# Attention and expert stages joined in one engine block with semaphore hand-over, a second PSUM home for the last batch's scores, and a widened down-projection matmul

A Trainium2 kernel in raw Bass, reviewed for correctness before it was run.

## The reference

~~~python
import numpy as np
import jax
import jax.numpy as jnp
def _softmax(x, axis=-1):
    return jax.nn.softmax(x, axis=axis)
def _gelu(x):
    return jax.nn.gelu(x, approximate=True)
def _silu(x):
    return jax.nn.silu(x)
def _sigmoid(x):
    return jax.nn.sigmoid(x)
def _layernorm(x, axis=-1, eps=1e-05):
    m = jnp.mean(x, axis=axis, keepdims=True)
    v = jnp.var(x, axis=axis, keepdims=True)
    return (x - m) / jnp.sqrt(v + eps)
def _scatter_add(tgt, idx, src, axis=0):
    return tgt.at[idx].add(src)
def _segment_sum(src, seg, n):
    return jax.ops.segment_sum(src, seg, n)
kernel_name = 'mk_flamingo_gated_d1_seqx_r4_aeed24'
def setup_inputs(seed: int=0):
    np.random.seed(seed)
    _w = jnp.asarray
    def _rec_inputs():
        import jax
        import jax.numpy as jnp
        _rk = jax.random.key(seed)
        x = -0.0002928 + 1 * jax.random.normal(jax.random.fold_in(_rk, 1), (16, 256, 256), jnp.float32)
        _lenS = 256 - jax.random.randint(jax.random.fold_in(_rk, 7), (16,), 0, max(1, 256 // 4) + 1, jnp.int32)
        _lenS2 = 256 - jax.random.randint(jax.random.fold_in(_rk, 8), (16,), 0, max(1, 256 // 4) + 1, jnp.int32)
        _ctx_1024P = jax.random.normal(jax.random.fold_in(_rk, 11), (16, 16, 256), jnp.float32)
        _ctx_1024c = jax.random.dirichlet(jax.random.fold_in(_rk, 511), 0.3 * jnp.ones((16,), jnp.float32), (16, 256))
        _ctx_1024t = jnp.einsum('bsk,bkd->bsd', _ctx_1024c, _ctx_1024P)
        _ctx_1024t = _ctx_1024t * jax.lax.rsqrt(jnp.mean(jnp.square(_ctx_1024t)) + 1e-12) * 0.953939
        ctx_1024 = -1.39393e-06 + 0.999914 * (_ctx_1024t + 0.3 * jax.random.normal(jax.random.fold_in(_rk, 611), (16, 256, 256), jnp.float32))
        _g = jax.random.normal(jax.random.fold_in(_rk, 9001), (2, 1), jnp.float32)
        _g = jnp.sign(_g) * jnp.maximum(jnp.abs(_g), 1.0) + (_g == 0) * 1.0
        g_xattn = _g[0]
        g_ffn = _g[1]
        return (x, ctx_1024, g_xattn, g_ffn)
    x, ctx_1024, g_xattn, g_ffn = _rec_inputs()
    def _L0_xattn_setup():
        import jax, jax.numpy as jnp
        import numpy as np
        D_MODEL = 256
        N_HEADS = 16
        D_K = D_MODEL // N_HEADS
        key = jax.random.key(seed)
        ks = jax.random.split(key, 11)
        B, S = (2, 512)
        scale = 0.02
        inp = {'q': jax.random.normal(ks[0], (B, S, D_MODEL), jnp.float32), 'k': jax.random.normal(ks[1], (B, S, D_MODEL), jnp.float32), 'v': jax.random.normal(ks[2], (B, S, D_MODEL), jnp.float32), 'w_q': jax.random.normal(ks[3], (D_MODEL, D_MODEL), jnp.float32) * scale, 'b_q': jnp.zeros((D_MODEL,), jnp.float32), 'w_k': jax.random.normal(ks[4], (D_MODEL, D_MODEL), jnp.float32) * scale, 'b_k': jnp.zeros((D_MODEL,), jnp.float32), 'w_v': jax.random.normal(ks[5], (D_MODEL, D_MODEL), jnp.float32) * scale, 'b_v': jnp.zeros((D_MODEL,), jnp.float32), 'w_o': jax.random.normal(ks[6], (D_MODEL, D_MODEL), jnp.float32) * scale, 'b_o': jnp.zeros((D_MODEL,), jnp.float32)}
        return inp
    _L0_xattn_all = _L0_xattn_setup()
    _L0_xattn_in = {k: v for k, v in _L0_xattn_all.items() if k in ('w_q', 'b_q', 'w_k', 'b_k', 'w_v', 'b_v', 'w_o', 'b_o')}
    del _L0_xattn_all
    def _L0_ffn_setup():
        import jax, jax.numpy as jnp
        import numpy as np
        E, K = (8, 2)
        key = jax.random.key(seed)
        ks = jax.random.split(key, 5)
        B, S, H, I = (2, 256, 256, 1024)
        scale_h = 1.0 / np.sqrt(H)
        scale_i = 1.0 / np.sqrt(I)
        return {'hidden_states': jax.random.normal(ks[0], (B, S, H), jnp.float32), 'conf_w': jax.random.normal(ks[1], (E, H), jnp.float32) * 0.1 * scale_h, 'conf_b': jnp.zeros((E,), jnp.float32), 'gate_w': jax.random.normal(ks[2], (E, I, H), jnp.float32) * scale_h, 'up_w': jax.random.normal(ks[3], (E, I, H), jnp.float32) * scale_h, 'down_w': jax.random.normal(ks[4], (E, H, I), jnp.float32) * scale_i, 'wealth': jnp.ones((E,), jnp.float32)}
    _L0_ffn_all = _L0_ffn_setup()
    _L0_ffn_in = {k: v for k, v in _L0_ffn_all.items() if k in ('conf_w', 'conf_b', 'gate_w', 'up_w', 'down_w', 'wealth')}
    del _L0_ffn_all
    return {'x': x, 'ctx_1024': ctx_1024, 'g_xattn': g_xattn, 'g_ffn': g_ffn, 'L0_xattn_w_q': _L0_xattn_in['w_q'], 'L0_xattn_b_q': _L0_xattn_in['b_q'], 'L0_xattn_w_k': _L0_xattn_in['w_k'], 'L0_xattn_b_k': _L0_xattn_in['b_k'], 'L0_xattn_w_v': _L0_xattn_in['w_v'], 'L0_xattn_b_v': _L0_xattn_in['b_v'], 'L0_xattn_w_o': _L0_xattn_in['w_o'], 'L0_xattn_b_o': _L0_xattn_in['b_o'], 'L0_ffn_conf_w': _L0_ffn_in['conf_w'], 'L0_ffn_conf_b': _L0_ffn_in['conf_b'], 'L0_ffn_gate_w': _L0_ffn_in['gate_w'], 'L0_ffn_up_w': _L0_ffn_in['up_w'], 'L0_ffn_down_w': _L0_ffn_in['down_w'], 'L0_ffn_wealth': _L0_ffn_in['wealth']}
def reference(x, ctx_1024, g_xattn, g_ffn, L0_xattn_w_q, L0_xattn_b_q, L0_xattn_w_k, L0_xattn_b_k, L0_xattn_w_v, L0_xattn_b_v, L0_xattn_w_o, L0_xattn_b_o, L0_ffn_conf_w, L0_ffn_conf_b, L0_ffn_gate_w, L0_ffn_up_w, L0_ffn_down_w, L0_ffn_wealth):
    import jax
    import jax.numpy as jnp
    def _L0_xattn_ref(q, k, v, w_q, b_q, w_k, b_k, w_v, b_v, w_o, b_o):
        import jax, jax.numpy as jnp
        import numpy as np
        D_MODEL = 256
        N_HEADS = 16
        D_K = D_MODEL // N_HEADS
        B, S, _ = q.shape
        def proj(x, w, b):
            return (x @ w.T + b).reshape(B, S, N_HEADS, D_K).transpose(0, 2, 1, 3)
        qh = proj(q, w_q, b_q)
        kh = proj(k, w_k, b_k)
        vh = proj(v, w_v, b_v)
        scores = jnp.einsum('bhqd,bhkd->bhqk', qh, kh) / jnp.sqrt(jnp.asarray(D_K, jnp.float32))
        attn = jax.nn.softmax(scores, axis=-1)
        out = jnp.einsum('bhqk,bhkd->bhqd', attn, vh)
        out = out.transpose(0, 2, 1, 3).reshape(B, S, D_MODEL)
        return out @ w_o.T + b_o
    def _L0_ffn_ref(hidden_states, conf_w, conf_b, gate_w, up_w, down_w, wealth):
        import jax, jax.numpy as jnp
        import numpy as np
        E, K = (8, 2)
        x = hidden_states
        confidences = jax.nn.sigmoid(jnp.einsum('bsh,eh->bse', x, conf_w) + conf_b)
        bids = confidences * wealth
        top_bids, selected_experts = jax.lax.top_k(bids, K)
        sorted_bids = -jnp.sort(-bids, axis=-1)
        payments = jnp.broadcast_to(sorted_bids[..., K:K + 1], top_bids.shape)
        routing_weights = jax.nn.softmax(top_bids, axis=-1)
        combine = jnp.sum(jax.nn.one_hot(selected_experts, E, dtype=x.dtype) * routing_weights[..., None], axis=2)
        def ffn(gw, uw, dw):
            g = jnp.einsum('bsh,ih->bsi', x, gw)
            u = jnp.einsum('bsh,ih->bsi', x, uw)
            return jnp.einsum('bsi,hi->bsh', jax.nn.silu(g) * u, dw)
        expert_out = jax.vmap(ffn)(gate_w, up_w, down_w)
        output = jnp.einsum('ebsh,bse->bsh', expert_out, combine)
        return output
    x = x + jnp.tanh(g_xattn[0]) * _L0_xattn_ref(_layernorm(x, axis=-1), ctx_1024, ctx_1024, L0_xattn_w_q, L0_xattn_b_q, L0_xattn_w_k, L0_xattn_b_k, L0_xattn_w_v, L0_xattn_b_v, L0_xattn_w_o, L0_xattn_b_o)
    x = x + jnp.tanh(g_ffn[0]) * _L0_ffn_ref(_layernorm(x, axis=-1), L0_ffn_conf_w, L0_ffn_conf_b, L0_ffn_gate_w, L0_ffn_up_w, L0_ffn_down_w, L0_ffn_wealth)
    return x
_drawn_inputs = setup_inputs
def setup_inputs(seed=0):
    import zlib
    import numpy as np
    out = dict(_drawn_inputs(seed))
    spreads = {'L0_xattn_b_q': (0.0, 0.8),
     'L0_xattn_b_k': (0.0, 0.8),
     'L0_xattn_b_v': (0.0, 0.1),
     'L0_xattn_b_o': (0.0, 0.1),
     'L0_ffn_conf_b': (0.0, 0.1),
     'L0_ffn_wealth': (1.0, 0.2)}
    factors = {'L0_xattn_w_q': 7.883, 'L0_xattn_w_k': 8.0}
    for name, (base, spread) in spreads.items():
        noise = np.random.default_rng([zlib.crc32(name.encode()), seed]).standard_normal(out[name].shape)
        drawn = base * np.exp(spread * noise) if base else spread * noise
        out[name] = jnp.asarray(drawn.astype(out[name].dtype))
    for name, factor in factors.items():
        out[name] = (out[name] * factor).astype(out[name].dtype)
    return out
~~~

## The kernel before

This version passed the check below.

Parts that the change does not touch are left out, as marked.

~~~python
import concourse.bass as bass
from concourse import mybir
from contextlib import ExitStack
BATCHES, SEQ, D = 16, 256, 256
HEADS, DK = 16, 16
EXPERTS, INNER = 8, 1024
P = 128
TOKENS = BATCHES * SEQ
HC = D // P
QT = SEQ // P
SLOT = 32
GROUPS = HEADS * SLOT // P
HPG = P // SLOT
STACK = 64
HPP = P // STACK
HPAIRS = HEADS // HPP
SHIFT = 3 * DK
TILE = 256
TT = TILE // P
FIRST = P
REGION = TOKENS + TILE
STAGES = 3
ROW = 272
COMB = D
TOKCOL = D + EXPERTS
NFIRST, NCONST = 6, 13
BLOCKS = P // DK // HPP
MISC = 3
IC = INNER // P
PAIRS = IC // 2
WCOLS = 3 * HC * INNER
EPS = 1e-5
FAR = -3.0e38
# ... lines 34 to 36 left out
ALU = mybir.AluOpType
ACT = mybir.ActivationFunctionType
AX = mybir.AxisListType
def build_program(nc, x, ctxT, wq, wk, wv, wo, bq, bk, bv, bo, confT, conf_b, wealth, g_attn, g_ffn,
                  gate_T, up_T, down_T, ident, tri, expert_row, expert_no, token_no, ones_at, pick_rows, pad_rows, out):
    disp = nc.dram_tensor("dispatched", [EXPERTS * REGION, ROW], fp32, kind="Internal").ap()
    with ExitStack() as keep:
        def sb(stack, name, shape, dt=fp32):
            return stack.enter_context(nc.sbuf_tensor(name, shape, dt))
        def sem(name):
            return keep.enter_context(nc.semaphore(name))
# ... lines 48 to 54 left out
        s_hi = sem("weights_hi")
        s_padded = [sem("expert0_padded"), sem("others_padded")]
        third = WCOLS // 3
        def load_third(eng, e, n, to):
            of = (gate_T, up_T, down_T)[n][e]
            eng.dma_start(to[:, n * third:(n + 1) * third], of).then_inc(s_stage[e % STAGES][n], 16)
        attention_stage(nc, sb, sem, load_third, stage, disp, out, x, ctxT, wq, wk, wv, wo,
                        bq, bk, bv, bo, confT, conf_b, wealth, g_attn, g_ffn, ident, tri,
                        expert_row, expert_no, token_no, ones_at, pick_rows, pad_rows, idn, pads, s_padded, counts, tiles)
        expert_stage(nc, sb, sem, load_third, disp, out, idn, tiles, stage, s_stage, s_hi, s_split, s_padded)
class Alone:
    def __init__(self, eng, name, seen):
        self.eng, self.seen, self.register = eng, seen, eng.alloc_register(name)
    def wait_ge(self, semaphore, value):
        if not isinstance(value, int):
            self.eng.reg_mov(self.register, value)
# ... lines 71 to 73 left out
def attention_stage(nc, sb_in, sem, load_third, stage, disp, out, x, ctxT, wq, wk, wv, wo,
                    bq, bk, bv, bo, confT, conf_b, wealth, g_attn, g_ffn, ident, tri,
                    expert_row, expert_no, token_no, ones_at, pick_rows, pad_rows, idn, pads, s_padded, counts, tiles):
    with ExitStack() as own:
# ... lines 78 to 150 left out
        scores = own.enter_context(nc.psum_tensor("scores", [P, HPP * QT, SEQ], fp32))
        maxps = own.enter_context(nc.psum_tensor("maxps", [P, 2, QT, SEQ], fp32))
        pv = own.enter_context(nc.psum_tensor("pv", [P, 512], fp32))
        misc = own.enter_context(nc.psum_tensor("misc", [P, MISC, 2, 256], fp32))
# ... lines 155 to 162 left out
        AHEAD, NEXT, LATE = ["K", "TX", "Q"], ["V", "MT"], ["RK"]
        BACK = ["TO0", "TO1", "TN", "WO", "TX2", "LG"]
        FULL = ["V", "TO0", "TO1", "K", "TX", "TN", "WO", "RK", "Q", "TX2", "MT", "LG"]
        class Use:
            def __init__(self, order, before, rounds=None):
                self.order, self.before = order, before
                self.phase, self.rounds = (before % MISC, before // MISC) if rounds is None else (0, rounds)
# ... lines 170 to 185 left out
        UNITS = ["S0", "S1", "S2", "S3", "S4", "K0", "S5", "S6", "S7", "K1", "Q0", "Q1"]
        STACKS = ["K0", "K1", "Q0", "Q1"]
        def units_before(b):
            last = isinstance(b, int) and b == BATCHES - 1
            return b * len(UNITS) + (2 * len(STACKS) if not last else len(STACKS))
        def unit(b, what):
            order = [n for n in UNITS if n not in STACKS] if isinstance(b, int) and b >= BATCHES - 2 else UNITS
            return units_before(b) + order.index(what)
        def first_stack_unit(b, what):
            return b * len(STACKS) + STACKS.index(what)
        def after_all(use):
            return use.before + len(use.order)
        PRO0 = Use(["TX", "K", "Q"], 0)
        PRO1 = Use(["V", "TX", "K", "Q", "MT"], after_all(PRO0))
        def without(*parts):
# ... lines 201 to 210 left out
        EPILOGUE = Use(without(AHEAD, NEXT), after_all(ITER15))
# ... lines 212 to 227 left out
                n[0] += 1
                assert n[0] <= each
                instruction.then_inc(s[name], 1)
                if n[0] - start > behind:
                    eng.wait_ge(s[name], b * each + n[0] - behind)
            return link
        def pad_experts(eng, experts):
            eng.wait_ge(s["pads_loaded"], 16)
            eng.wait_ge(s["counted"], 1)
            for e in experts:
                n = eng.value_load(counts[0:1, e:e + 1], min_val=0, max_val=TOKENS)
                eng.dma_start(disp[bass.ds(n + e * REGION, TILE)].rearrange("(t p) d -> p t d", p=P),
                              pads[:].unsqueeze(1).to_broadcast([P, TT, ROW])).then_inc(s_padded[min(e, 1)], 16)
        block = own.enter_context(nc.Block())
        @block.sync
        def _(sp):
            def load_x(b, loaded="x_loaded"):
                sp.dma_start(x_all[:, b], x[b].rearrange("(t p) d -> p t d", p=P)).then_inc(s[loaded], 16)
            def load(of_all, name):
                for to, of in of_all:
                    sp.dma_start(to, of).then_inc(s[name], 16)
            def load_ctx(b, par):
                if not is_first(b):
                    sp.wait_ge(s["ctx_loaded"], b * 16)
                sp.dma_start(cT[par][:], ctxT[bass.ds(b, 1)].rearrange("o (c p) s -> p (o c) s", p=P)).then_inc(s["ctx_loaded"], 16)
            load_x(0)
            first = ((idn[:], ident), (wk_s[:], wk.rearrange("(c p) n -> p c n", p=P)), (bk_s[:], bk),
# ... lines 255 to 260 left out
            load_ctx(1, 1)
            sp.wait_ge(s["x_loaded"], 16)
            load_x(1)
            consts = ((wv_s[:], wv.rearrange("(c p) n -> p c n", p=P)), (bv_s[:], bv),
# ... lines 265 to 272 left out
            def store_shift(b, par, use):
                use.read(sp, "MT")
                for u in range(HPP):
                    row_ = u * STACK + SHIFT
                    sp.dma_start(q[par][row_:row_ + 1].bitcast(fp32), max_rows[u * HPAIRS:(u + 1) * HPAIRS].bitcast(fp32)).then_inc(s["shifted"], 16)
            for b in range(2, BATCHES):
                load_x(b, "x_rest_loaded")
            store_shift(0, 0, PRO1)
            sp.wait_ge(s["pads_loaded"], 16)
            sp.dma_start(out[TOKENS:], pads[:, 0:D]).then_inc(s["pads_stored"], 16)
            def store_residual(b, use):
                use.read(sp, "WO")
                sp.dma_start(out[bass.ds(b * SEQ, SEQ)].rearrange("(t p) d -> p t d", p=P),
                             x_all[:, bass.ds(b, 1)].rearrange("p o t d -> p (o t) d")).then_inc(s["x2_stored"], 16)
            def body(b, par, use, ahead, nxt, back, late):
                if ahead:
                    sp.wait_ge(s["misc_written"], use.before)
                    load_ctx(b + 2, par)
                if back:
                    store_residual(b - 1, use)
                if nxt:
                    store_shift(b + 1, 1 - par, use)
            over_batches(sp, body)
            store_residual(BATCHES - 1, EPILOGUE)
            pad_experts(sp, range(0, EXPERTS, 2))
            sp.wait_ge(s["x2_stored"], 16 * BATCHES)
            sp.wait_ge(s["pads_stored"], 16)
        @block.tensor
        def _(pe):
            mm = nc.tensor.matmul
            def turn(source, what, use):
                use.free(pe, what)
                for t in range(QT):
                    for c in range(HC):
                        last = nc.tensor.transpose(use.bank(what)[:, c, t * P:(t + 1) * P], source[:, t, c * P:(c + 1) * P], idn[:])
                last.then_inc(s["misc_written"], 1)
            def turn_x(b, use):
                pe.wait_ge(s["ln_done"], b * QT + QT)
                turn(xn, "TX", use)
            def project(weights, source, what, use):
                use.free(pe, what)
                for o in range(HC):
# ... lines 315 to 323 left out
            def project_v(par, use):
# ... lines 325 to 328 left out
                last.then_inc(s["misc_written"], 1)
            def write_unit(n):
                if not (isinstance(n, int) and n == 0):
                    pe.wait_ge(s["unit_read"], n)
            def stack(b, what, c, n):
                if c == 0:
                    pe.wait_ge(s["q_split" if what == "Q" else "k_split"], b + 1)
                write_unit(n)
                for i in range(QT):
# ... lines 338 to 343 left out
            def max_scores(b, par, pair, units):
                if pair == 0:
                    pe.wait_ge(s["unit_read"], units)
                if not (is_first(b) and pair == 0):
                    pe.wait_ge(s["max_taken"], b * HPAIRS + pair)
                for t in range(QT):
                    for u in range(HPP):
# ... lines 351 to 353 left out
            def turn_maxima(b, use):
                pe.wait_ge(s["max_taken"], b * HPAIRS + HPAIRS)
                use.free(pe, "MT")
                for t in range(QT):
                    last = nc.tensor.transpose(use.bank("MT")[0:HEADS, 0, t * P:(t + 1) * P], max_neg[:, t, :], idn[:])
                last.then_inc(s["misc_written"], 1)
            def score(b, par, pair):
                if pair == 0:
                    pe.wait_ge(s["shifted"], b * (16 * HPP) + 16 * HPP)
                write_unit(unit(b, f"S{pair}"))
                for t in range(QT):
                    for u in range(HPP):
                        r = slice(u * STACK, (u + 1) * STACK)
                        last = mm(scores[:, u * QT + t, :], k[par][r, pair, t * P:(t + 1) * P], q[par][r, pair, :],
                                  start=True, stop=True)
                last.then_inc(s["unit_written"], 1)
            def weigh(b, par, g):
                pe.wait_ge(s["unit_read"], unit(b, f"S{2 * g + 1}") + 1)
                if not (is_first(b) and g == 0):
                    pe.wait_ge(s["pv_read"], b * GROUPS + g)
# ... lines 374 to 498 left out
            turn_x2(last_batch, last_batch % 2, EPILOGUE)
            logits(EPILOGUE)
            ranks(last_batch, EPILOGUE2)
            pe.wait_ge(s["rows_ready"], BATCHES)
            EPILOGUE2.free(pe, "COUNT")
            mm(EPILOGUE2.bank("COUNT")[:, 0, 0:EXPERTS], ones[:], macc[:], start=True, stop=True).then_inc(s["misc_written"], 1)
        @block.scalar
        def _(act):
            def exps(b, pair):
                act.wait_ge(s["unit_written"], unit(b, f"S{pair}") + 1)
                g = pair // 2
                if not (is_first(b) and g < 2):
                    act.wait_ge(s["pv_done"], b * GROUPS + (g - 1))
                at = pair % 2 * HPP
                nc.scalar.activation(probs[g % 2][:, at:at + HPP].rearrange("p u t s -> p (u t) s"), scores[:],
                                     ACT.Exp).then_inc(s["unit_read"], 1)
            def read_stack(par, what, c, n):
                to, bias = (q, 0.0) if what == "Q" else (k, ones_row[:, 0:1])
                act.wait_ge(s["unit_written"], n + 1)
                nc.scalar.activation(to[par][:, c * BLOCKS:(c + 1) * BLOCKS, :], scores[:], ACT.Identity,
                                     bias=bias).then_inc(s["unit_read"], 1)
            def norm_x(b):
                act.wait_ge(s["ln_scaled"], b + 1)
                for t in range(QT):
                    nc.scalar.activation(xn[:, t, :], of_batch(b, t), ACT.Identity,
                                         bias=shift[:, t:t + 1], scale=rstd[:, t:t + 1]).then_inc(s["ln_done"], 1)
            def norm_x2(b, par):
                act.wait_ge(s["ln2_scaled"], b + 1)
                if not (isinstance(b, int) and b < 2):
                    act.wait_ge(s["scattered"], (b - 1) * (16 * 2 * QT))
                for t in range(QT):
                    nc.scalar.activation(row[par][:, t, 0:D], of_batch(b, t), ACT.Identity, bias=shift2[:, t:t + 1],
                                         scale=rstd2[:, t:t + 1]).then_inc(s["ln2_done"], 1)
            def read_whole(to, what, use):
                use.written(act, what)
                nc.scalar.activation(to, use.bank(what)[:], ACT.Copy).then_inc(use.freed(what), 1)
            def read_dense(b, what, bias, scale, use):
                use.written(act, what)
                if not is_first(b):
                    act.wait_ge(s["q_split" if what == "Q" else "k_split"], b)
                for c in range(HC):
                    last = nc.scalar.activation(dense[what][:, c, :], use.bank(what)[:, c, :], ACT.Identity, bias=bias[:, c:c + 1], scale=scale)
# ... lines 541 to 545 left out
            def read_pv(b, g):
                act.wait_ge(s["pv_done"], b * GROUPS + (g + 1))
                nc.scalar.activation(oS[:, g, :], pv[:, 0:SEQ], ACT.Copy).then_inc(s["pv_read"], 1)
            def sigmoid(use):
                use.read(act, "LG")
                nc.scalar.activation(ez[:], z[:], ACT.Exp, scale=-1.0).then_inc(s["sigmoid_half_ready"], 1)
            def second_weight(b):
                act.wait_ge(s["masks_ready"], b + 1)
                nc.scalar.activation(ed[:], dv[:], ACT.Exp).then_inc(s["second_ready"], 1)
            def high_part(b, what, use):
# ... lines 556 to 612 left out
            read_whole(oT[:], "TN", EPILOGUE)
            second_weight(BATCHES - 2)
            norm_x2(BATCHES - 1, (BATCHES - 1) % 2)
            read_whole(x2T[:], "TX2", EPILOGUE)
            sigmoid(EPILOGUE)
            second_weight(BATCHES - 1)
            pad_experts(act, range(1, EXPERTS, 2))
        @block.vector
        def _(dve):
            V = nc.vector
            alone = Alone(dve, "dve_awaited", (s["x_loaded"], 16))
            both8 = [P, QT, EXPERTS]
            def spread(column):
                return column[:].unsqueeze(2).to_broadcast(both8)
            def stats_x(b):
                if isinstance(b, int) and b < 2:
                    dve.wait_ge(s["x_loaded"], b * 16 + 16)
                else:
                    dve.wait_ge(s["x_rest_loaded"], 16 * (BATCHES - 2))
                if not is_first(b):
                    alone.wait_ge(s["ln_stats"], b)
# ... lines 634 to 641 left out
            def norm_heads(b, t, use):
# ... lines 643 to 646 left out
                V.tensor_tensor(on[:, t, :].rearrange("p (h d) -> p h d", d=DK), heads[:, :, 0:DK],
                                rsum[:, t, :].unsqueeze(2).to_broadcast([P, HEADS, DK]), ALU.mult).then_inc(use.freed(f"TO{t}"), 1)
            def residual(b, use):
                use.written(dve, "WO")
# ... lines 651 to 654 left out
                V.scalar_tensor_tensor(xb, use.bank("WO")[:].rearrange("p t d -> p (t d)"), tg[:, 0:1], xb,
                                       ALU.mult, ALU.add).then_inc(use.freed("WO"), 1)
                use.read(alone, "WO")
                link = chain(alone, "ln2_chain", QT, b)
# ... lines 659 to 802 left out
            EPILOGUE2.written(dve, "COUNT")
            link = chain(dve, "count_chain", 2, 0)
            link(V.tensor_copy(counts[:], EPILOGUE2.bank("COUNT")[:, 0, 0:EXPERTS]))
            link(V.tensor_scalar(tiles[:], EPILOGUE2.bank("COUNT")[:, 0, 0:EXPERTS], float(TILE - 1 - FIRST), None, ALU.add))
            V.tensor_single_scalar(tiles[:], tiles[:], TILE.bit_length() - 1, ALU.arith_shift_right).then_inc(s["counted"], 1)
            dve.wait_ge(s["counted"], 1)
        @block.gpsimd
        def _(pool):
            G = nc.gpsimd
            alone = Alone(pool, "pool_awaited", (s["half_made"], 1))
            def scale_of(b, name, stats_ready, mv_, rstd_, shift_, done):
                alone.wait_ge(s[stats_ready], b + 1)
                link = chain(alone, name, 3, b)
                link(G.tensor_scalar(rstd_[:], mv_[:, :, 1], EPS, None, ALU.add))
                link(G.tensor_tensor(rstd_[:], rstd_[:], minus_half[:], ALU.pow))
                link(G.tensor_tensor(shift_[:], mv_[:, :, 0], rstd_[:], ALU.mult))
                G.tensor_scalar(shift_[:], shift_[:], -1.0, None, ALU.mult).then_inc(s[done], 1)
            def scale_x(b):
                scale_of(b, "scale_chain", "ln_stats", mv, rstd, shift, "ln_scaled")
            def add_bias(b):
                pool.wait_ge(s["ln_done"], b * QT + QT)
                xb = x_all[:, bass.ds(b, 1)].rearrange("p o t d -> p (o t) d")
                G.tensor_tensor(xb, xb, bo_s[:].unsqueeze(1).to_broadcast([P, QT, D]), ALU.add).then_inc(s["bias_added"], 1)
            def split(b, what, use, units):
                use.read(alone, what)
                if not is_first(b):
                    alone.wait_ge(s["unit_written"], units)
                G.tensor_copy(high[what][:], dense[what][:]).then_inc(s["high_chain"], 1)
                alone.wait_ge(s["high_chain"], b * 2 + (1 if what == "K" else 2))
                G.tensor_tensor(rest[what][:], dense[what][:], high[what][:].bitcast(fp32),
                                ALU.subtract).then_inc(s["q_split" if what == "Q" else "k_split"], 1)
            def scatter(b, par):
                alone.wait_ge(s["rows_ready"], b + 1)
                for t in range(QT):
                    for c in range(2):
                        pool.indirect_dma_start(disp, bass.IndirectOffsetOnAxis(posi[:, c, t:t + 1], axis=0),
                                                row[par][:, t, :], None).then_inc(s["scattered"], 16)
            G.memset(minus_half[:], -0.5).then_inc(s["half_made"], 1)
            pool.wait_ge(s["half_made"], 1)
            scale_x(0)
            scale_x(1)
            pool.wait_ge(s["first_loaded"], 16 * NFIRST)
            pool.wait_ge(s["ctx_loaded"], 32)
            for n in range(3):
                load_third(pool, 0, n, stage)
            pool.wait_ge(s["consts_loaded"], 16 * NCONST)
            pool.wait_ge(s["consts_made"], 2)
            G.tensor_scalar(bo_s[:], bo_s[:], tg[:, 0:1], None, ALU.mult).then_inc(s["values_made"], 1)
            pool.wait_ge(s["values_made"], 1)
            add_bias(0)
            add_bias(1)
# ... lines 854 to 863 left out
                if ahead:
                    add_bias(b + 2)
            over_batches(pool, body)
            scale_of(BATCHES - 1, "scale2_chain", "ln2_stats", mv2, rstd2, shift2, "ln2_scaled")
            scatter(BATCHES - 2, BATCHES % 2)
            scatter(BATCHES - 1, (BATCHES - 1) % 2)
            pool.wait_ge(s["scattered"], BATCHES * 16 * 2 * QT)
def expert_stage(nc, sb_in, sem, load_third, disp, out, idn, tiles, stage, s_stage, s_hi, s_split, s_padded):
    with ExitStack() as own:
        def sb(name, shape, dt=fp32):
            return sb_in(own, name, shape, dt)
        stages = [stage] + [sb(f"stage{i}", [P, WCOLS]) for i in range(1, STAGES)]
        hi = sb("w_hi", [P, WCOLS], f32r)
        lo = sb("w_lo", [P, WCOLS], f32r)
        xg = sb("xg", [P, TT, ROW])
        x_hi = sb("x_hi", [P, HC, TILE], f32r)
        x_lo = sb("x_lo", [P, HC, TILE], f32r)
        x_full = sb("x_full", [P, HC, FIRST])
        silu = [sb(f"silu{i}", [P, 2, TILE]) for i in range(2)]
        h = [sb(f"h{i}", [P, 2, TILE]) for i in range(2)]
        h_hi = sb("h_hi", [P, IC, TILE], f32r)
        h_lo = sb("h_lo", [P, IC, TILE], f32r)
        hT = [sb(f"hT{i}", [P, IC // 2, FIRST]) for i in range(2)]
        weight = sb("weight", [P, TT])
        token = sb("token", [P, TT], i32)
        y = sb("y", [P, TT, D])
        noted_weight = sb("noted_weight", [P, TT])
        noted_token = sb("noted_token", [P, TT], i32)
        note = sb("note", [P, 4])
        turned = own.enter_context(nc.psum_tensor("turned", [P, HC, TILE], fp32))
        gate = [own.enter_context(nc.psum_tensor(f"gate{i}", [P, 2, TILE], fp32)) for i in range(2)]
        up = [own.enter_context(nc.psum_tensor(f"up{i}", [P, 2, TILE], fp32)) for i in range(2)]
        down = [own.enter_context(nc.psum_tensor(f"down{i}", [P, 512], fp32)) for i in range(TT)]
        flip = own.enter_context(nc.psum_tensor("flip", [P, IC // 2, FIRST], fp32))
# ... lines 898 to 905 left out
        s_made = sem("gate_up_empty")
        s_hhi = sem("h_hi_ready")
        s_hlo = sem("h_lo_ready")
        s_flip = sem("h_turned")
        s_flipped = sem("h_turned_read")
        s_down = sem("down_written")
        s_y = sem("down_read")
        s_added = sem("added")
        s_first_added = sem("first_added")
        third = WCOLS // 3
        HALVES = [(0, 0), (1, 0), (0, 1), (1, 1), (2, 0), (2, 1)]
        def part(n, half):
            start = n * third + half * (third // 2)
            return slice(start, start + third // 2)
        def weights(of, mat):
            return of[:, mat * third:(mat + 1) * third].rearrange("p (c n) -> p c n", c=IC if mat == 2 else HC)
        def wait_stage(eng, e, n):
            eng.wait_ge(s_stage[e % STAGES][n], 16 * (e // STAGES + 1))
        def over_tiles(eng, name, first, rest, before_rest=None):
            r = eng.alloc_register(name)
            eng.reg_mov(r, 0)
# ... lines 927 to 954 left out
                        rest(e, j, done, done + (e + 1))
                        eng.reg_add(r, r, 1)
                nc.switch_bb(end)
            return eng.snap(r)
        def is_zero(n):
            return isinstance(n, int) and n == 0
        block = own.enter_context(nc.Block())
        @block.sync
        def _(sp):
            def load_rows(first_row):
                sp.dma_start(xg[:], disp[bass.ds(first_row, TILE)].rearrange("(t p) d -> p t d", p=P)).then_inc(s_rows, 16)
            def first(e, r, n):
                if not is_zero(n):
                    sp.wait_ge(s_noted, n)
                if e < 2:
                    sp.wait_ge(s_padded[e], 16 if e == 0 else 16 * (EXPERTS - 1))
                load_rows(e * REGION)
            def rest(e, j, r, n):
                sp.wait_ge(s_noted, n)
                load_rows(j * TILE + (e * REGION + FIRST))
            done = over_tiles(sp, "sp_count", first, rest)
            sp.wait_ge(s_noted, done + EXPERTS)
            load_rows(0)
        @block.tensor
        def _(pe):
            mm = nc.tensor.matmul
            def turn_rows(after_load):
                pe.wait_ge(s_rows, after_load)
                for t in range(TT):
                    for c in range(HC):
                        last = nc.tensor.transpose(turned[:, c, t * P:(t + 1) * P], xg[:, t, c * P:(c + 1) * P], idn[:])
# ... lines 986 to 996 left out
            def contract(pair, r_before, n):
                pe.wait_ge(s_hlo, r_before * PAIRS + (pair + 1))
                if pair == 0:
                    pe.wait_ge(s_y, n * TT)
                for i in (2 * pair, 2 * pair + 1):
                    for t in range(TT):
                        for m, (r, w) in enumerate(((h_hi, hi), (h_lo, hi), (h_hi, lo))):
                            last = mm(down[t][:, 0:D], r[:, i, t * P:(t + 1) * P], weights(w, 2)[:, i, :],
                                      start=i == 0 and m == 0, stop=i == IC - 1 and m == 2)
                if pair == PAIRS - 1:
                    last.then_inc(s_down, 1)
            def rest(e, j, r, n):
                pe.wait_ge(s_xlo, n + 1)
                gate_up(0, n)
                gate_up(1, n)
# ... lines 1012 to 1018 left out
            def before_rest(e):
                for n in range(3):
                    pe.wait_ge(s_split[n], 2 * (e + 1))
            def first_gate_up(e, half, n):
                pe.wait_ge(s_made, n * PAIRS + (half + 1))
# ... lines 1024 to 1046 left out
            def first(e, r, n):
# ... lines 1048 to 1053 left out
                if not is_zero(n):
                    pe.wait_ge(s_y, n * TT)
                first_contract(e, 0, (0, 1))
                flip_h(e, 1, n)
                first_contract(e, 0, (2, 3))
                first_contract(e, 1, range(IC // 2)).then_inc(s_down, 1)
            turn_rows(16)
            over_tiles_hinted(pe, "pe_count", first, rest, before_rest)
        @block.scalar
        def _(act):
            def high_of_rows(done):
                act.wait_ge(s_turned, done)
                nc.scalar.activation(x_full[:], turned[:, :, 0:FIRST], ACT.Copy)
                nc.scalar.activation(x_hi[:], turned[:], ACT.Copy).then_inc(s_xhi, 1)
            def rest(e, j, r, n):
                for pair in range(PAIRS):
                    act.wait_ge(s_pair, n * PAIRS + (pair + 1))
                    nc.scalar.activation(silu[pair % 2][:], gate[pair % 2][:], ACT.Silu).then_inc(s_silu, 1)
                    act.wait_ge(s_made, n * PAIRS + (pair + 3))
                    nc.scalar.activation(h_hi[:, 2 * pair:2 * pair + 2, :], h[pair % 2][:], ACT.Copy).then_inc(s_hhi, 1)
                high_of_rows(n + 2)
            def first(e, r, n):
                def round_weights(*halves):
                    for m, half in halves:
                        wait_stage(act, e, m)
                        nc.scalar.activation(hi[:, part(m, half)], stages[e % STAGES][:, part(m, half)], ACT.Copy).then_inc(s_hi, 1)
                def first_silu(half):
                    act.wait_ge(s_pair, n * PAIRS + (2 * half + 2))
                    nc.scalar.activation(silu[half][:], gate[half][:], ACT.Silu).then_inc(s_silu, 2)
                def read_flip(half):
                    act.wait_ge(s_flip, 2 * e + half + 1)
                    nc.scalar.activation(hT[half][:], flip[:], ACT.Copy).then_inc(s_flipped, 1)
                round_weights(*HALVES[:3])
                first_silu(0)
                if not is_zero(n):
                    act.wait_ge(s_down, n)
                round_weights(*HALVES[3:5])
                first_silu(1)
                read_flip(0)
                round_weights(*HALVES[5:])
                read_flip(1)
                high_of_rows(n + 2)
            high_of_rows(1)
            over_tiles(act, "act_count", first, rest)
        @block.vector
        def _(dve):
            V = nc.vector
            def rest_of_rows(done):
                dve.wait_ge(s_xhi, done)
                V.tensor_tensor(x_lo[:], turned[:], x_hi[:].bitcast(fp32), ALU.subtract).then_inc(s_xlo, 1)
            def note_rows(e):
                V.tensor_copy(noted_token[:], xg[:, :, TOKCOL].bitcast(i32))
                V.tensor_copy(noted_weight[:], xg[:, :, COMB + e]).then_inc(s_noted, 1)
            def next_rows(r, n, firsts):
                dve.wait_ge(s_noted, n + 1)
                if firsts > 0:
                    dve.wait_ge(s_added, r * (16 * TT) + 16)
                if firsts > 1:
                    dve.wait_ge(s_first_added, 16 * (firsts - 1))
                V.tensor_copy(token[:], noted_token[:])
                V.tensor_copy(weight[:], noted_weight[:]).then_inc(s_moved, 1)
                rest_of_rows(n + 2)
                dve.wait_ge(s_moved, n + 1)
                dve.wait_ge(s_down, n + 1)
            def rest(e, j, r, n):
                note_rows(e)
                dve.wait_ge(s_flipped, 2 * e + 2)
                for pair in range(PAIRS):
                    dve.wait_ge(s_silu, n * PAIRS + (pair + 1))
                    V.tensor_tensor(h[pair % 2][:], silu[pair % 2][:], up[pair % 2][:], ALU.mult).then_inc(s_made, 1)
                    dve.wait_ge(s_hhi, r * PAIRS + (pair + 1))
                    V.tensor_tensor(h_lo[:, 2 * pair:2 * pair + 2, :], h[pair % 2][:],
                                    h_hi[:, 2 * pair:2 * pair + 2, :].bitcast(fp32), ALU.subtract).then_inc(s_hlo, 1)
                next_rows(r, n, e + 1)
                for t in range(TT):
                    V.tensor_scalar(y[:, t, :], down[t][:, 0:D], weight[:, t:t + 1], None, ALU.mult).then_inc(s_y, 1)
            def first(e, r, n):
                def rest_of_weights(*halves):
                    for m, half in halves:
                        dve.wait_ge(s_hi, len(HALVES) * e + HALVES.index((m, half)) + 1)
                        V.tensor_tensor(lo[:, part(m, half)], stages[e % STAGES][:, part(m, half)],
                                        hi[:, part(m, half)].bitcast(fp32), ALU.subtract).then_inc(s_split[m], 1)
                def first_h(half):
                    if e > 0:
                        dve.wait_ge(s_flipped, 2 * e)
                    dve.wait_ge(s_silu, n * PAIRS + (2 * half + 2))
                    V.tensor_tensor(h[half][:], silu[half][:], up[half][:], ALU.mult).then_inc(s_made, 2)
                note_rows(e)
                rest_of_weights(*HALVES[:2])
                first_h(0)
                rest_of_weights(*HALVES[2:4])
                first_h(1)
                rest_of_weights(*HALVES[4:])
                next_rows(r, n, e)
                V.tensor_scalar(y[:, 0, :], down[0][:, 0:D], weight[:, 0:1], None, ALU.mult).then_inc(s_y, TT)
            V.memset(note[:], 0.0).then_inc(s_made, 2)
            rest_of_rows(1)
            over_tiles(dve, "dve_count", first, rest)
        @block.gpsimd
        def _(pool):
            alone = Alone(pool, "pool_awaited2", (s_stage[0][0], 16))
            def wait_added(firsts, r, t=0):
                alone.wait_ge(s_added, r * (16 * TT) + 16 * (t + 1))
                if firsts > 1:
                    pool.wait_ge(s_first_added, 16 * (firsts - 1))
            def load_weights(e):
                for n in range(3):
                    load_third(pool, e, n, stages[e % STAGES])
            for e in range(1, STAGES):
                load_weights(e)
            def first(e, r, n):
                if 0 < e and e + STAGES - 1 < EXPERTS:
                    alone.wait_ge(s_down, n)
                    for m in range(3):
                        pool.wait_ge(s_split[m], 2 * e)
                    load_weights(e + STAGES - 1)
                pool.wait_ge(s_y, n * TT + TT)
                if e > 0:
                    wait_added(e, r)
                pool.indirect_dma_start(out, bass.IndirectOffsetOnAxis(token[:, 0:1], axis=0),
                                        y[:, 0, :], None, compute_op=ALU.add).then_inc(s_added if e == 0 else s_first_added, 16)
            def rest(e, j, r, n):
                for t in range(TT):
                    pool.wait_ge(s_y, n * TT + (t + 1))
                    wait_added(e + 1, r, t)
                    pool.indirect_dma_start(out, bass.IndirectOffsetOnAxis(token[:, t:t + 1], axis=0),
                                            y[:, t, :], None, compute_op=ALU.add).then_inc(s_added, 16)
            done = over_tiles(pool, "pool_count", first, rest)
            wait_added(EXPERTS, done)
def kernel(x, ctx_1024, g_xattn, g_ffn, L0_xattn_w_q, L0_xattn_b_q, L0_xattn_w_k, L0_xattn_b_k,
           L0_xattn_w_v, L0_xattn_b_v, L0_xattn_w_o, L0_xattn_b_o, L0_ffn_conf_w, L0_ffn_conf_b,
           L0_ffn_gate_w, L0_ffn_up_w, L0_ffn_down_w, L0_ffn_wealth):
    import numpy as np
    import concourse.bacc as bacc
    from concourse.bass_utils import run_bass_kernel_spmd
    def a(value):
# ... lines 1190 to 1196 left out
    def on_partitions(row, repeat=1):
        return np.ascontiguousarray(np.broadcast_to(np.tile(row.reshape(-1), repeat), (P, row.size * repeat)))
# ... lines 1199 to 1243 left out
    handles = {name: nc.dram_tensor(name, list(v.shape), mybir.dt.from_np(v.dtype), kind="ExternalInput").ap()
               for name, v in arrays.items()}
    out = nc.dram_tensor("out", [TOKENS + P, D], fp32, kind="ExternalOutput").ap()
# ... lines 1247 to 1250 left out
~~~

## The change

The change removes the block boundary between the attention and expert stages. Each engine now runs from one stage into the next, and only the waits in `attention_over` guard the memory that the expert tensors take over. In the last batch the scores alternate between `scores` and the idle `maxps` banks, so that PE can write one pair while ScalarE exponentiates the other. The down projection keeps the high and low weight parts in one tensor, so a single 512-column matmul replaces two 256-column ones, and VectorE adds the halves on the way out. A trailing Silu on ScalarE brings in the activation table before the experts need it.

~~~diff
--- before.py
+++ after.py
@@ -57,12 +57,33 @@
         third = WCOLS // 3
         def load_third(eng, e, n, to):
             of = (gate_T, up_T, down_T)[n][e]
             eng.dma_start(to[:, n * third:(n + 1) * third], of).then_inc(s_stage[e % STAGES][n], 16)
-        attention_stage(nc, sb, sem, load_third, stage, disp, out, x, ctxT, wq, wk, wv, wo,
+        *attention, attention_over = attention_stage(nc, sb, sem, load_third, stage, disp, out, x, ctxT, wq, wk, wv, wo,
                         bq, bk, bv, bo, confT, conf_b, wealth, g_attn, g_ffn, ident, tri,
                         expert_row, expert_no, token_no, ones_at, pick_rows, pad_rows, idn, pads, s_padded, counts, tiles)
-        expert_stage(nc, sb, sem, load_third, disp, out, idn, tiles, stage, s_stage, s_hi, s_split, s_padded)
+        experts = expert_stage(nc, sb, sem, load_third, disp, out, idn, tiles, stage, s_stage, s_hi, s_split, s_padded, attention_over)
+        block = keep.enter_context(nc.Block())
+        @block.sync
+        def _(sp):
+            attention[0](sp)
+            experts[0](sp)
+        @block.tensor
+        def _(pe):
+            attention[1](pe)
+            experts[1](pe)
+        @block.scalar
+        def _(act):
+            attention[2](act)
+            experts[2](act)
+        @block.vector
+        def _(dve):
+            attention[3](dve)
+            experts[3](dve)
+        @block.gpsimd
+        def _(pool):
+            attention[4](pool)
+            experts[4](pool)
 class Alone:
     def __init__(self, eng, name, seen):
         self.eng, self.seen, self.register = eng, seen, eng.alloc_register(name)
     def wait_ge(self, semaphore, value):
@@ -190,8 +211,14 @@
             return b * len(UNITS) + (2 * len(STACKS) if not last else len(STACKS))
         def unit(b, what):
             order = [n for n in UNITS if n not in STACKS] if isinstance(b, int) and b >= BATCHES - 2 else UNITS
             return units_before(b) + order.index(what)
+        def has_two_homes(b):
+            return isinstance(b, int) and b == BATCHES - 1
+        def home(b, pair):
+            if has_two_homes(b) and pair % 2:
+                return maxps[:].rearrange("p u t s -> p (u t) s")
+            return scores[:]
         def first_stack_unit(b, what):
             return b * len(STACKS) + STACKS.index(what)
         def after_all(use):
             return use.before + len(use.order)
@@ -230,18 +257,21 @@
                 instruction.then_inc(s[name], 1)
                 if n[0] - start > behind:
                     eng.wait_ge(s[name], b * each + n[0] - behind)
             return link
+        def attention_over(eng):
+            eng.wait_ge(s["counted"], 1)
+            eng.wait_ge(s["second_ready"], BATCHES + 1)
+            eng.wait_ge(s["scattered"], BATCHES * 16 * 2 * QT)
+            eng.wait_ge(s["x2_stored"], 16 * BATCHES)
         def pad_experts(eng, experts):
             eng.wait_ge(s["pads_loaded"], 16)
             eng.wait_ge(s["counted"], 1)
             for e in experts:
                 n = eng.value_load(counts[0:1, e:e + 1], min_val=0, max_val=TOKENS)
                 eng.dma_start(disp[bass.ds(n + e * REGION, TILE)].rearrange("(t p) d -> p t d", p=P),
                               pads[:].unsqueeze(1).to_broadcast([P, TT, ROW])).then_inc(s_padded[min(e, 1)], 16)
-        block = own.enter_context(nc.Block())
-        @block.sync
-        def _(sp):
+        def sync_attention(sp):
             def load_x(b, loaded="x_loaded"):
                 sp.dma_start(x_all[:, b], x[b].rearrange("(t p) d -> p t d", p=P)).then_inc(s[loaded], 16)
             def load(of_all, name):
                 for to, of in of_all:
@@ -296,10 +326,9 @@
             store_residual(BATCHES - 1, EPILOGUE)
             pad_experts(sp, range(0, EXPERTS, 2))
             sp.wait_ge(s["x2_stored"], 16 * BATCHES)
             sp.wait_ge(s["pads_stored"], 16)
-        @block.tensor
-        def _(pe):
+        def tensor_attention(pe):
             mm = nc.tensor.matmul
             def turn(source, what, use):
                 use.free(pe, what)
                 for t in range(QT):
@@ -359,13 +388,19 @@
                 last.then_inc(s["misc_written"], 1)
             def score(b, par, pair):
                 if pair == 0:
                     pe.wait_ge(s["shifted"], b * (16 * HPP) + 16 * HPP)
-                write_unit(unit(b, f"S{pair}"))
+                if has_two_homes(b) and pair > 0:
+                    if pair == 1:
+                        pe.wait_ge(s["max_taken"], BATCHES * HPAIRS)
+                    write_unit(unit(b, f"S{pair}") - 1)
+                else:
+                    write_unit(unit(b, f"S{pair}"))
+                to = home(b, pair)
                 for t in range(QT):
                     for u in range(HPP):
                         r = slice(u * STACK, (u + 1) * STACK)
-                        last = mm(scores[:, u * QT + t, :], k[par][r, pair, t * P:(t + 1) * P], q[par][r, pair, :],
+                        last = mm(to[:, u * QT + t, :], k[par][r, pair, t * P:(t + 1) * P], q[par][r, pair, :],
                                   start=True, stop=True)
                 last.then_inc(s["unit_written"], 1)
             def weigh(b, par, g):
                 pe.wait_ge(s["unit_read"], unit(b, f"S{2 * g + 1}") + 1)
@@ -501,17 +536,16 @@
             ranks(last_batch, EPILOGUE2)
             pe.wait_ge(s["rows_ready"], BATCHES)
             EPILOGUE2.free(pe, "COUNT")
             mm(EPILOGUE2.bank("COUNT")[:, 0, 0:EXPERTS], ones[:], macc[:], start=True, stop=True).then_inc(s["misc_written"], 1)
-        @block.scalar
-        def _(act):
+        def scalar_attention(act):
             def exps(b, pair):
                 act.wait_ge(s["unit_written"], unit(b, f"S{pair}") + 1)
                 g = pair // 2
                 if not (is_first(b) and g < 2):
                     act.wait_ge(s["pv_done"], b * GROUPS + (g - 1))
                 at = pair % 2 * HPP
-                nc.scalar.activation(probs[g % 2][:, at:at + HPP].rearrange("p u t s -> p (u t) s"), scores[:],
+                nc.scalar.activation(probs[g % 2][:, at:at + HPP].rearrange("p u t s -> p (u t) s"), home(b, pair),
                                      ACT.Exp).then_inc(s["unit_read"], 1)
             def read_stack(par, what, c, n):
                 to, bias = (q, 0.0) if what == "Q" else (k, ones_row[:, 0:1])
                 act.wait_ge(s["unit_written"], n + 1)
@@ -615,11 +649,11 @@
             norm_x2(BATCHES - 1, (BATCHES - 1) % 2)
             read_whole(x2T[:], "TX2", EPILOGUE)
             sigmoid(EPILOGUE)
             second_weight(BATCHES - 1)
+            nc.scalar.activation(ez[:], z[:], ACT.Silu).then_inc(s["second_ready"], 1)
             pad_experts(act, range(1, EXPERTS, 2))
-        @block.vector
-        def _(dve):
+        def vector_attention(dve):
             V = nc.vector
             alone = Alone(dve, "dve_awaited", (s["x_loaded"], 16))
             both8 = [P, QT, EXPERTS]
             def spread(column):
@@ -805,10 +839,9 @@
             link(V.tensor_copy(counts[:], EPILOGUE2.bank("COUNT")[:, 0, 0:EXPERTS]))
             link(V.tensor_scalar(tiles[:], EPILOGUE2.bank("COUNT")[:, 0, 0:EXPERTS], float(TILE - 1 - FIRST), None, ALU.add))
             V.tensor_single_scalar(tiles[:], tiles[:], TILE.bit_length() - 1, ALU.arith_shift_right).then_inc(s["counted"], 1)
             dve.wait_ge(s["counted"], 1)
-        @block.gpsimd
-        def _(pool):
+        def gpsimd_attention(pool):
             G = nc.gpsimd
             alone = Alone(pool, "pool_awaited", (s["half_made"], 1))
             def scale_of(b, name, stats_ready, mv_, rstd_, shift_, done):
                 alone.wait_ge(s[stats_ready], b + 1)
@@ -866,16 +899,16 @@
             over_batches(pool, body)
             scale_of(BATCHES - 1, "scale2_chain", "ln2_stats", mv2, rstd2, shift2, "ln2_scaled")
             scatter(BATCHES - 2, BATCHES % 2)
             scatter(BATCHES - 1, (BATCHES - 1) % 2)
-            pool.wait_ge(s["scattered"], BATCHES * 16 * 2 * QT)
-def expert_stage(nc, sb_in, sem, load_third, disp, out, idn, tiles, stage, s_stage, s_hi, s_split, s_padded):
+        return sync_attention, tensor_attention, scalar_attention, vector_attention, gpsimd_attention, attention_over
+def expert_stage(nc, sb_in, sem, load_third, disp, out, idn, tiles, stage, s_stage, s_hi, s_split, s_padded, attention_over):
     with ExitStack() as own:
         def sb(name, shape, dt=fp32):
             return sb_in(own, name, shape, dt)
         stages = [stage] + [sb(f"stage{i}", [P, WCOLS]) for i in range(1, STAGES)]
-        hi = sb("w_hi", [P, WCOLS], f32r)
-        lo = sb("w_lo", [P, WCOLS], f32r)
+        split = sb("w_split", [P, 2, WCOLS], f32r)
+        hi, lo = split[:, 0, :], split[:, 1, :]
         xg = sb("xg", [P, TT, ROW])
         x_hi = sb("x_hi", [P, HC, TILE], f32r)
         x_lo = sb("x_lo", [P, HC, TILE], f32r)
         x_full = sb("x_full", [P, HC, FIRST])
@@ -886,8 +919,9 @@
         hT = [sb(f"hT{i}", [P, IC // 2, FIRST]) for i in range(2)]
         weight = sb("weight", [P, TT])
         token = sb("token", [P, TT], i32)
         y = sb("y", [P, TT, D])
+        y_rest = sb("y_rest", [P, TT, D])
         noted_weight = sb("noted_weight", [P, TT])
         noted_token = sb("noted_token", [P, TT], i32)
         note = sb("note", [P, 4])
         turned = own.enter_context(nc.psum_tensor("turned", [P, HC, TILE], fp32))
@@ -908,8 +942,9 @@
         s_hlo = sem("h_lo_ready")
         s_flip = sem("h_turned")
         s_flipped = sem("h_turned_read")
         s_down = sem("down_written")
+        s_y_rest = sem("down_rest_read")
         s_y = sem("down_read")
         s_added = sem("added")
         s_first_added = sem("first_added")
         third = WCOLS // 3
@@ -957,11 +992,9 @@
                 nc.switch_bb(end)
             return eng.snap(r)
         def is_zero(n):
             return isinstance(n, int) and n == 0
-        block = own.enter_context(nc.Block())
-        @block.sync
-        def _(sp):
+        def sync_experts(sp):
             def load_rows(first_row):
                 sp.dma_start(xg[:], disp[bass.ds(first_row, TILE)].rearrange("(t p) d -> p t d", p=P)).then_inc(s_rows, 16)
             def first(e, r, n):
                 if not is_zero(n):
@@ -971,13 +1004,13 @@
                 load_rows(e * REGION)
             def rest(e, j, r, n):
                 sp.wait_ge(s_noted, n)
                 load_rows(j * TILE + (e * REGION + FIRST))
+            attention_over(sp)
             done = over_tiles(sp, "sp_count", first, rest)
             sp.wait_ge(s_noted, done + EXPERTS)
             load_rows(0)
-        @block.tensor
-        def _(pe):
+        def tensor_experts(pe):
             mm = nc.tensor.matmul
             def turn_rows(after_load):
                 pe.wait_ge(s_rows, after_load)
                 for t in range(TT):
@@ -999,11 +1032,13 @@
                 if pair == 0:
                     pe.wait_ge(s_y, n * TT)
                 for i in (2 * pair, 2 * pair + 1):
                     for t in range(TT):
-                        for m, (r, w) in enumerate(((h_hi, hi), (h_lo, hi), (h_hi, lo))):
-                            last = mm(down[t][:, 0:D], r[:, i, t * P:(t + 1) * P], weights(w, 2)[:, i, :],
-                                      start=i == 0 and m == 0, stop=i == IC - 1 and m == 2)
+                        rows, cols = slice(t * P, (t + 1) * P), slice(2 * third + i * D, 2 * third + (i + 1) * D)
+                        mm(down[t][:].rearrange("p (n d) -> p n d", n=2), h_hi[:, i, rows], split[:, :, cols],
+                           start=i == 0, stop=False, skip_group_check=True)
+                        last = mm(down[t][:, 0:D], h_lo[:, i, rows], hi[:, cols],
+                                  start=False, stop=i == IC - 1, skip_group_check=True)
                 if pair == PAIRS - 1:
                     last.then_inc(s_down, 1)
             def rest(e, j, r, n):
                 pe.wait_ge(s_xlo, n + 1)
@@ -1058,10 +1093,9 @@
                 first_contract(e, 0, (2, 3))
                 first_contract(e, 1, range(IC // 2)).then_inc(s_down, 1)
             turn_rows(16)
             over_tiles_hinted(pe, "pe_count", first, rest, before_rest)
-        @block.scalar
-        def _(act):
+        def scalar_experts(act):
             def high_of_rows(done):
                 act.wait_ge(s_turned, done)
                 nc.scalar.activation(x_full[:], turned[:, :, 0:FIRST], ACT.Copy)
                 nc.scalar.activation(x_hi[:], turned[:], ACT.Copy).then_inc(s_xhi, 1)
@@ -1094,10 +1128,9 @@
                 read_flip(1)
                 high_of_rows(n + 2)
             high_of_rows(1)
             over_tiles(act, "act_count", first, rest)
-        @block.vector
-        def _(dve):
+        def vector_experts(dve):
             V = nc.vector
             def rest_of_rows(done):
                 dve.wait_ge(s_xhi, done)
                 V.tensor_tensor(x_lo[:], turned[:], x_hi[:].bitcast(fp32), ALU.subtract).then_inc(s_xlo, 1)
@@ -1125,9 +1158,13 @@
                     V.tensor_tensor(h_lo[:, 2 * pair:2 * pair + 2, :], h[pair % 2][:],
                                     h_hi[:, 2 * pair:2 * pair + 2, :].bitcast(fp32), ALU.subtract).then_inc(s_hlo, 1)
                 next_rows(r, n, e + 1)
                 for t in range(TT):
-                    V.tensor_scalar(y[:, t, :], down[t][:, 0:D], weight[:, t:t + 1], None, ALU.mult).then_inc(s_y, 1)
+                    V.tensor_scalar(y_rest[:, t, :], down[t][:, D:2 * D], weight[:, t:t + 1], None, ALU.mult).then_inc(s_y_rest, 1)
+                for t in range(TT):
+                    dve.wait_ge(s_y_rest, r * TT + (t + 1))
+                    V.scalar_tensor_tensor(y[:, t, :], down[t][:, 0:D], weight[:, t:t + 1], y_rest[:, t, :],
+                                           ALU.mult, ALU.add).then_inc(s_y, 1)
             def first(e, r, n):
                 def rest_of_weights(*halves):
                     for m, half in halves:
                         dve.wait_ge(s_hi, len(HALVES) * e + HALVES.index((m, half)) + 1)
@@ -1145,21 +1182,22 @@
                 first_h(1)
                 rest_of_weights(*HALVES[4:])
                 next_rows(r, n, e)
                 V.tensor_scalar(y[:, 0, :], down[0][:, 0:D], weight[:, 0:1], None, ALU.mult).then_inc(s_y, TT)
+            attention_over(dve)
             V.memset(note[:], 0.0).then_inc(s_made, 2)
             rest_of_rows(1)
             over_tiles(dve, "dve_count", first, rest)
-        @block.gpsimd
-        def _(pool):
+        def gpsimd_experts(pool):
             alone = Alone(pool, "pool_awaited2", (s_stage[0][0], 16))
             def wait_added(firsts, r, t=0):
                 alone.wait_ge(s_added, r * (16 * TT) + 16 * (t + 1))
                 if firsts > 1:
                     pool.wait_ge(s_first_added, 16 * (firsts - 1))
             def load_weights(e):
                 for n in range(3):
                     load_third(pool, e, n, stages[e % STAGES])
+            attention_over(pool)
             for e in range(1, STAGES):
                 load_weights(e)
             def first(e, r, n):
                 if 0 < e and e + STAGES - 1 < EXPERTS:
@@ -1179,8 +1217,9 @@
                     pool.indirect_dma_start(out, bass.IndirectOffsetOnAxis(token[:, t:t + 1], axis=0),
                                             y[:, t, :], None, compute_op=ALU.add).then_inc(s_added, 16)
             done = over_tiles(pool, "pool_count", first, rest)
             wait_added(EXPERTS, done)
+        return sync_experts, tensor_experts, scalar_experts, vector_experts, gpsimd_experts
 def kernel(x, ctx_1024, g_xattn, g_ffn, L0_xattn_w_q, L0_xattn_b_q, L0_xattn_w_k, L0_xattn_b_k,
            L0_xattn_w_v, L0_xattn_b_v, L0_xattn_w_o, L0_xattn_b_o, L0_ffn_conf_w, L0_ffn_conf_b,
            L0_ffn_gate_w, L0_ffn_up_w, L0_ffn_down_w, L0_ffn_wealth):
     import numpy as np
~~~

## The check

The check is the build for the chip, then a run in the instruction-level simulator with its race detector on. The run must end, and the outputs must be finite and agree with the reference within bounds. The ways it can end:

A. it passes
B. a data race: two accesses to the same memory (SBUF, PSUM or DRAM) that nothing orders, a PSUM bank conflict among them
C. a semaphore race: a wait that different increments can meet, or an increment or clear that is not ordered with a wait and can change what the wait sees
D. deadlock or hang: instructions wait on each other for ever, whether the build finds the cycle, the simulator stops, or the run times out
E. NaN or inf turns up in an output or on the way
F. wrong values: finite, but they differ from the reference by more than the check allows
G. a read of memory that was never written or still holds another tile's data, or an access out of bounds
H. the build refuses the kernel: no space, an operand or instruction that the hardware rules do not allow, or a check of the builder such as low-precision accumulation
I. the chip stops the program with an error

## The review, before the run

**Hand-over of reused memory (riskiest).** Attention's SBUF and PSUM are released when `attention_stage` returns, so expert tensors lie over them, and no block end separates the two any more. `attention_over` waits on four things:
- `counted` is DVE's last attention instruction. It follows the COUNT matmul, which is PE's last.
- `second_ready` at 17 means 16 `second_weight` calls plus the new Silu, ScalarE's last attention activation.
- `scattered` at 16·16·2·2 = 1024 covers every scatter DMA.
- `x2_stored` at 256 covers every residual store.

Pool's last compute feeds `ln2_scaled`, which ScalarE awaits in `norm_x2(BATCHES - 1, ...)` before that Silu. The `shifted` DMAs are all awaited by `score(15, 0)`.

SP, DVE and Pool call `attention_over` directly. PE starts with `pe.wait_ge(s_rows, after_load)`, fed by a load that SP issues after its own `attention_over`. ScalarE starts with `s_turned`, which comes from PE. Both are therefore ordered transitively. The same path orders PE's read of `tiles`, assuming the elided loop header reads it after `turn_rows(16)`. ScalarE awaits `counted` itself in `pad_experts`.

`pads`, `counts`, `tiles`, `idn` and `stage` are made outside either stage, so they are not reused.

**DRAM.** SP waits for `scattered` and `s_padded` before reading `disp`. Pool's accumulates into `out` follow `x2_stored`. The pad rows of `out` follow `pads_stored`, through SP, `s_rows` and `s_y`.

**Hang.** Every wait in `attention_over` is met by attention code that precedes all expert code on its engine. The old block boundary imposed at least as much order, so no cycle appears.

**Two homes.** For b = 15, `units_before` is 15·12 + 4 = 184.
- Pair 0 waits for `unit_read` 184 and writes `scores`.
- Pair 1 waits for `max_taken` 128 = 16·8, so DVE has finished with `maxps`. It then waits for 184.
- Pair 2 waits for 185, so pair 0 has been read. Pair 3 waits for 186, so pair 1 has been read.

Each home is rewritten only after its own exponential. The two homes occupy different pairs of banks, so PE and ScalarE do not meet in one. `exps` uses the same `home(b, pair)`, and both views are [P, 4, 256].

**Down projection.** `cols` starts at `2 * third + i * D`, the same columns as `weights(w, 2)[:, i, :]`. The output is 512 fp32, one 2 KiB bank, which the Trainium skill's PSUM page gives as the limit of one matmul. At i = 0 the wide matmul sets `start` and writes all 512 columns. The `h_lo` matmul then accumulates on columns 0:256 with `start=False`. No second start clears bits inside the group. Columns 256:512 are fully written before DVE reads them, and `s_down` sits on the last matmul. `skip_group_check` is set on both matmuls.

PE's rewrite of `down` waits for `s_y`. That increment now comes from the `scalar_tensor_tensor`, after both halves have been read.

**Weight reuse.** ScalarE's early `HALVES[:3]` writes touch only thirds 0 and 1 of `hi`. Its write of third 2 follows `act.wait_ge(s_down, n)`. DVE writes `lo` only after the previous tile's `s_down`. Even the full span of the strided `split[:, :, cols]` read is safe.

**`y_rest`.** There are two increments per rest tile, and the wait is `r * TT + (t + 1)`, so the counts match. Reuse on the next tile follows `s_added`. The instruction has one PSUM input and the same argument order as `residual`.

**Silu preload.** Its write of `ez` follows `masks_ready` 16, which should follow DVE's use of `ez`. Its result is unused.

**Space.** `split` equals the old `hi` plus `lo`, 48 KiB per partition. `y_rest` adds 2 KiB. The expert stage totals about 160 KiB, under the roughly 208 KiB usable on the SBUF page.

**Numerics.** The same three products are summed, with only the final addition moved.

**Least trust.** The hand-over deserves it: tensor handles are sliced after their contexts have closed, and any attention access outside the four semaphores would be a race. No such access was found in the visible code.

A 78%, B 7%, C 2%, D 2%, E 1%, F 2%, G 2%, H 5%, I 1%

Forecast: A

## The result

The version passed the check. It also gave the right result on a Trainium2 chip.

## Why

The version passed the check and gave the right result on the chip. No earlier try and no run with a part left out is shown, so the reasons below come from the code. Every "slip" is not run.

**Hand-over between the stages.** The expert tensors can take over memory that attention has released, and the block end that separated the two is gone. `attention_over` replaces it with four waits.
- `counted` is raised by DVE's last attention instruction, after the COUNT matmul that ends PE's part.
- `second_ready` at `BATCHES + 1` is 17: sixteen `second_weight` calls plus the new Silu, ScalarE's last attention activation.
- `scattered` must reach 16·16·2·2 = 1024, which is every scatter.
- `x2_stored` must reach 256, which is every residual store.

SP, DVE and Pool wait on all four before they touch expert memory. PE's first expert instruction waits on `s_rows`, which SP's load raises after SP's own `attention_over`. ScalarE's first waits on `s_turned`, which follows from PE's transposes.

One slip would be to wait for `BATCHES` instead of `BATCHES + 1`. The Silu's write to `ez` would then be covered by none of the four waits. Another would be to drop `attention_over(pool)`. The weight loads into the new stage buffers could then start while residual stores are still reading `x_all`. Whether either shows as a race depends on addresses that are not shown.

**Two homes for the scores.** For batch 15, `units_before` is 15·12 + 4 = 184. Pairs 0 and 1 both wait for `unit_read` 184, pair 2 for 185 and pair 3 for 186. Each home is therefore rewritten only after its own exponential. `exps` picks the bank with the same `home(b, pair)`. A wait one lower still, `unit(b, f"S{pair}") - 2`, would no longer keep pair 2 from writing `scores` while pair 0 is being read.

The explicit wait on `max_taken` 128 looks redundant. Pair 0 already waits for `shifted` 512. The last two of those DMAs follow the "MT" transposes of batch 15, and `turn_maxima` itself waits for 15·8 + 8 = 128.

**Wide down projection.** At `i == 0` the first matmul has `start=True` and writes all 512 columns of `down[t]`, one whole bank. The `h_lo` matmul has `start=False` and adds to columns 0 to 255. The left half ends as h_hi·hi + h_lo·hi and the right half as h_hi·lo, the same three products as before.

A start flag on the `h_lo` matmul as well would have gone wrong. The Trainium skill's PSUM page says a start clears the written bits of the whole bank. The h_hi·hi term of that step would be overwritten, and the right half's first term would be overwritten by the next wide matmul.

**Reading the two halves.** `y_rest` is written by a `tensor_scalar` that raises `s_y_rest`. The `scalar_tensor_tensor` waits for `r * TT + (t + 1)` and only then raises `s_y`. PE's `pe.wait_ge(s_y, n * TT)` therefore covers both reads of the bank. Had `s_y` stayed on the first of the two instructions, PE's wait would no longer have covered the read of the left half, and Pool could have added an unfinished `y`.

**Reuse of the weights.** The wide matmul reads third 2 of `hi` and of `lo` together. For every expert after the first, ScalarE rounds third 2 only after `act.wait_ge(s_down, n)`. DVE reaches its next writes to `lo` only after `dve.wait_ge(s_down, n + 1)` of the tile before.

**Not settled.** Most of `over_tiles` and `over_tiles_hinted`, `first_contract`, and the memory addresses are not visible. The pass shows they fit, but not which orderings are the only ones holding. No timing is shown, so the gain from the Silu preload is open as well.

## On a chip

The check counts a PSUM bank conflict as a data race, so the simulator's pass speaks to that too; the Trainium skill's PSUM page says such a collision on the chip raises an error and can return wrong data, near the edge of the overlap even without the error. Here a chip result is reported and was right, but nothing shown says how often it ran.

## The review in hindsight

The forecast was right. What decided it was the hand-over paragraph. It matched each of the four waits to the last attention instruction or transfer it stands for, counted 17, 1024 and 256, and then followed PE and ScalarE through `s_rows` and `s_turned`, since neither calls `attention_over` itself. The unit counts of 184 to 186 and the one-start argument for `down[t]` closed the other two changes.

One small addition: the review says of pair 1 that it "waits for `max_taken` 128 = 16·8, so DVE has finished with `maxps`". That is right, but the wait is not the only thing that carries the conclusion. The `shifted` wait of pair 0 already implies the same fact through `turn_maxima`, so removing the line would probably change nothing.

The review rightly left its least trust on attention accesses outside the four semaphores, because part of that code is left out.

## What to carry to other kernels

When a block boundary between two stages that share memory is removed, list each engine's last access and each kind of DMA in the old stage, and find the wait that covers it on every engine that starts the new stage, directly or through another engine. When two matmuls of different widths accumulate in one PSUM bank, check that no matmul after the first carries the start flag while that sum is open, and that every column read later is written by a matmul after that clear. When one read of a bank becomes two, what the bank's next writer waits for must cover both.
